# A change to a kernel

A Trainium2 kernel in raw Bass. Each change is traced through the code before it is run; then its result is given, and at the end why.

## The inputs

The reference program's inputs, by name, type and shape:

~~~text
x: float32 [8, 512, 256]
ctx_1024: float32 [8, 512, 256]
L0_attn_w_q: float32 [16, 64, 256]
L0_attn_w_k: float32 [16, 64, 256]
L0_attn_w_v: float32 [16, 64, 256]
L0_attn_w_o: float32 [1024, 256]
L0_xattn_Wq: float32 [256, 256]
L0_xattn_Wk: float32 [256, 256]
L0_xattn_Wv: float32 [256, 256]
L0_ffn_g1: float32 [256]
L0_ffn_g2: float32 [256]
L0_ffn_Wq: float32 [256, 256]
L0_ffn_Wkc: float32 [64, 256]
L0_ffn_Wvc: float32 [64, 256]
L0_ffn_Wo: float32 [256, 256]
L0_ffn_Wr: float32 [8, 256]
L0_ffn_expert_bias: float32 [8]
L0_ffn_sW1: float32 [256, 256]
L0_ffn_sW2: float32 [256, 256]
L0_ffn_sW3: float32 [256, 256]
L0_ffn_eW1: float32 [8, 256, 256]
L0_ffn_eW2: float32 [8, 256, 256]
L0_ffn_eW3: float32 [8, 256, 256]
~~~

## The kernel

This version passes the check below. Parts that the changes do not touch are left out, as marked.

~~~python
from contextlib import ExitStack
import numpy as np
import concourse.bass as bass
from concourse import mybir
F32 = mybir.dt.float32
F16 = mybir.dt.float16
BF16 = mybir.dt.bfloat16
ALU = mybir.AluOpType
ACT = mybir.ActivationFunctionType
AX = mybir.AxisListType
P = 128
T = 512
C = 256
CK = C // P
TT = T // P
WS = 16.0
LN_EPS = 1e-5
NEG = -1e30
def after(eng, sem, n):
    if n > 0:
        eng.wait_ge(sem, n)
class Names:
    def __init__(self, nc, mem, keep, prefix):
        self.nc, self.mem, self.keep, self.prefix = nc, mem, keep, prefix
    def sb(self, name, shape, dt):
        return self.mem.enter_context(self.nc.sbuf_tensor(f"{self.prefix}_{name}", shape, dt))
    def ps(self, name):
        return self.mem.enter_context(self.nc.psum_tensor(f"{self.prefix}_{name}", [P, T], F32))
    def sem(self, name):
        return self.keep.enter_context(self.nc.semaphore(f"{self.prefix}_{name}"))
def split_terms(w_hi, w_lo, x_hi, x_lo):
    return ((w_hi, x_hi), (w_lo, x_hi), (w_hi, x_lo))
class Consts:
    def __init__(self, nc, ctx):
        def sb(name, shape, dt):
            return ctx.enter_context(nc.sbuf_tensor(name, shape, dt))
# ... lines 37 to 42 left out
        self.ready = ctx.enter_context(nc.semaphore("consts_ready"))
# ... lines 44 to 52 left out
        eng.affine_select(out=self.mask_qk[:, :], in_=self.mask_qk[:, :], compare_op=ALU.is_ge, fill=NEG,
                          base=0, pattern=[[-1, P]], channel_multiplier=1).then_inc(self.ready, 1)
        eng.affine_select(out=self.mask_kq[:, :], in_=self.mask_kq[:, :], compare_op=ALU.is_ge, fill=NEG,
                          base=0, pattern=[[1, P]], channel_multiplier=-1).then_inc(self.ready, 1)
        eng.memset(self.neg_half[:, :], -0.5).then_inc(self.ready, 1)
def turned(eng, bank, x16, k):
    for kc in range(CK):
# ... lines 60 to 77 left out
    def load(self, eng, i):
        if i < len(self.chunks):
            after(eng, self.split_done, i + 1 - self.buffers)
            eng.dma_start(self.staged(i), self.chunks[i][0]).then_inc(self.landed[i % self.buffers], 16)
    def high(self, eng, i):
        _, hi, _, gain = self.chunks[i]
        eng.wait_ge(self.landed[i % self.buffers], 16 * (i // self.buffers + 1))
        eng.activation(hi, self.staged(i), ACT.Copy, scale=WS if gain is None else gain).then_inc(self.hi_done, 1)
    def low(self, eng, i):
        _, hi, lo, gain = self.chunks[i]
        eng.wait_ge(self.landed[i % self.buffers], 16 * (i // self.buffers + 1))
        eng.wait_ge(self.hi_done, i + 1)
        eng.scalar_tensor_tensor(out=lo, in0=self.staged(i), scalar=WS if gain is None else gain, in1=hi,
                                 op0=ALU.mult, op1=ALU.subtract).then_inc(self.split_done, 1)
def self_attention(nc, keep, mem, k, x_res, x_dram, wqk_dram, wv_dram, wo_dram, B):
    H, D = 16, 64
    GH = 4
# ... lines 95 to 99 left out
    sb, ps, sem = names.sb, names.ps, names.sem
# ... lines 101 to 132 left out
    RS = sb("RS", [P, T], F32)
    Y = sb("Y", [P, 2, T], F32)
# ... lines 135 to 137 left out
    pS = [ps("pS0"), ps("pS1")]
# ... lines 139 to 148 left out
    s_s, s_e, s_av = sem("scores"), sem("exp"), sem("av")
    s_ln, s_rc, s_y = sem("ln"), sem("recip"), sem("y")
    s_yh, s_yl = sem("yhi"), sem("ylo")
# ... lines 152 to 173 left out
        kc, at = SLOTS[sl][-1]
# ... lines 175 to 241 left out
        def weighted_values(u, i):
            j, sl = i // NS, i % NS
            eng.wait_ge(s_e, US * u + i + 1)
            if sl == 0:
                after(eng, s_y, GH * u + j - 1)
            if i == 0:
                eng.wait_ge(s_vout, 2 * u + 2)
            for kc, at in SLOTS[sl]:
                m = eng.matmul(pa[j % 2][:, P * kc:T], V[:, u % 2, kc, j, :], PR[:, i % 4, at:at + T - P * kc],
                               start=(kc == 0), stop=(kc == TT - 1))
            m.then_inc(s_av, 1)
# ... lines 253 to 360 left out
    def vector_program(eng):
# ... lines 362 to 421 left out
        for s in range(NU + 1):
# ... lines 423 to 428 left out
            for i in range(US):
# ... lines 430 to 440 left out
                first, rest = maxima_of(i)
# ... lines 442 to 524 left out
def cross_attention(nc, keep, mem, k, x_res, ctx_dram, scratch, wq_dram, wk_dram, wv_dram, B, spent):
    H, D = 16, 16
    GH = 4
    NG = H // GH
    NP = H // 2
# ... lines 530 to 535 left out
    sb, ps, sem = names.sb, names.ps, names.sem
# ... lines 537 to 559 left out
    YS = sb("YS", [P, T], F32)
# ... lines 561 to 565 left out
    pS = [ps("pS0"), ps("pS1")]
# ... lines 567 to 573 left out
    s_st, s_one = sem("stored"), sem("ones_placed")
# ... lines 575 to 578 left out
    s_s, s_e, s_av = sem("scores"), sem("exp"), sem("av")
# ... lines 580 to 614 left out
    def tensor_program(eng):
# ... lines 616 to 666 left out
        def scores(u, i):
# ... lines 668 to 676 left out
        def weighted_values(u, kc, half):
            b, g = u // NG, u % NG
            if half == 0:
                eng.wait_ge(s_e, SU * u + GH * (kc + 1))
                if kc == 0:
                    after(eng, s_ys, u)
                    eng.wait_ge(s_vo, 2 * b + 2)
            q = slice(half * HT, (half + 1) * HT)
            for j in range(GH):
                m = eng.matmul(pa[2 * D * j:2 * D * (j + 1), q], V[:, b % 2, kc, GH * g + j, :], PR[:, kc, j, q],
                               start=(kc == 0 and half == 0), stop=(kc == TT - 1), skip_group_check=True)
            if half == 1:
                m.then_inc(s_av, 1)
# ... lines 690 to 794 left out
    def scalar_program(eng):
# ... lines 796 to 818 left out
        def exponentials(u, i):
# ... lines 820 to 936 left out
    def gpsimd_program(eng):
# ... lines 938 to 950 left out
        def residual(u):
            b, g = u // NG, u % NG
            eng.wait_ge(s_ot, u + 1)
            xr = x_res[:, b * TT:(b + 1) * TT, g * GH * D:(g + 1) * GH * D]
# ... lines 955 to 1066 left out
def side_by_side(*threads):
    at = [next(t, None) for t in threads]
    while any(a is not None for a in at):
        n = min((a, i) for i, a in enumerate(at) if a is not None)[1]
# ... lines 1071 to 1078 stand in the diff
            for i, steps in enumerate(threads):
# ... lines 1080 to 1089 stand in the diff
                t = max(t, free.get(e, 0.0))
                self.at.setdefault((e, name), t)
                free[e] = t + us
                t += us + self.HOP
# ... lines 1094 to 1099 stand in the diff
    def enter_context(self, context):
        handle = self.stack.enter_context(context)
        self.handles.append(handle)
        return handle
class Group:
    def __init__(self, nc, n, first, count, ER):
        self.first, self.count = first, count
# ... lines 1107 to 1113 left out
        self.made = nc.dram_tensor(f"made{n}", [self.tiles * P, C], F32, kind="Internal").ap()
def moe_block(nc, keep, mem, k, x_res, out_dram, d, B):
    NE = 9
    ER = NE - 1
    n2 = max(1, B // 4)
    groups = [Group(nc, 0, 0, B - n2, ER), Group(nc, 1, B - n2, n2, ER)]
# ... lines 1120 to 1139 left out
def moe_attention(nc, keep, mem, k, x_res, d, B, groups, shared):
    H, D = 4, 64
    NE = 9
    ER = NE - 1
# ... lines 1144 to 1147 left out
    sb, ps, sem = names.sb, names.ps, names.sem
# ... lines 1149 to 1192 left out
    MR = sb("MR", [P, 2, 2, T], F16)
# ... lines 1194 to 1199 left out
    RS = sb("RS", [P, T], F32)
    Y = sb("Y", [P, 2, T], F32)
# ... lines 1202 to 1205 left out
    L, E = (sb(n, [P, TT, ER], F32) for n in ("L", "E"))
# ... lines 1207 to 1211 left out
    before = sb("before", [P, P], BF16)
    ones16 = sb("ones16", [P, P], BF16)
    RK = sb("RK", [P, TT, ER], F32)
# ... lines 1215 to 1232 left out
    pS = [ps("pS0"), ps("pS1")]
    pv, pu = ps("pv"), ps("pu")
# ... lines 1235 to 1237 left out
    s_m1, s_m2, s_m3, s_r1 = sem("m1"), sem("m2"), sem("m3"), sem("rms1")
    s_nhi, s_nlo, s_xt, s_xe = sem("nhi"), sem("nlo"), sem("xt"), sem("xe")
# ... lines 1240 to 1246 stand in the diff
    s_log, s_lm, s_rx, s_re, s_r = sem("logits"), sem("logits_max"), sem("router_in"), sem("router_exp"), sem("router_step")
    s_h1, s_th, s_a, s_h3, s_hh = sem("h1"), sem("tanh"), sem("a"), sem("h3"), sem("h")
    s_hhi, s_hlo, s_o, s_acc = sem("hhi"), sem("hlo"), sem("o"), sem("acc")
    s_hot, s_rk, s_rko, s_slot, s_idx = sem("hot"), sem("rank"), sem("rank_out"), sem("slots"), sem("sent_at")
# ... lines 1251 to 1253 left out
    TABLE_STEPS = 23
    def base_at(b):
        return b + (1 if b >= groups[1].first else 0)
    def group_of(b):
        return 1 if b >= groups[1].first else 0
    def group_end(b):
# ... lines 1260 to 1266 stand in the diff
                 (("NP2", b), [("NP1", b)] + of(("XR", b - 3), ("F3", b - 3)), [("POOL", 5.5)]),
                 (("N4", b), [("NP2", b)] + of(("XT", b - 1, 1)), [("ACT", 2.0), ("DVE", 1.2)])]
        front += [(("XT", b, h), [("N4", b)] + of(("NM", b - 1)), [("PE", 0.5), ("DVE", 0.7)]) for h in range(2)]
        front += [(("QK", b, 0), [("XT", b, 1)] + of(("S", b - 2, 7)), [("PE", 1.3), ("ACT", 0.6), ("DVE", 0.7)]),
                  (("QK", b, 1), [("XT", b, 1)], [("PE", 1.3), ("ACT", 0.6), ("DVE", 0.7)]),
                  (("QK", b, 2), [("QK", b, 0)], [("PE", 1.3), ("ACT", 0.6), ("DVE", 0.7)]),
                  (("V", b), [("QK", b, 1)] + of(("AV", b - 2, 7)), [("PE", 0.8), ("ACT", 0.4)])]
        front += [(("MX", b, i), [("MX", b, i - 1) if i else ("QK", b, 2), ("V", b)], [("PE", 0.3), ("DVE", 1.4)])
# ... lines 1275 to 1317 stand in the diff
        for b in range(B):
            yield from thread(b)
    def half(side):
        return slice(side * D, (side + 1) * D)
    def tensor_program(eng):
# ... lines 1323 to 1330 left out
        def front(b):
# ... lines 1332 to 1369 left out
            eng.transpose(pf[0][0:16, 0:P], NM[:, :], k.id32[:, :]).then_inc(s_nt, 1)
        def scores(b, i):
# ... lines 1372 to 1378 stand in the diff
                    r = half(side)
                    l, q = ((K[0][r, par, ks], Q[0][r, par, pair, :]), (K[1][r, par, ks], Q[0][r, par, pair, :]),
                            (K[0][r, par, ks], Q[1][r, par, pair, :]), (first_row[r, :], MR[r, par, pair, :]))[n]
                    if n == 0:
                        after(eng, s_e, 16 * b + 2 * i - 1 + side)
                    m = eng.matmul(pS[side][:, :], l, q, start=(n == 0), stop=(n == 3))
                    if n == 3:
                        m.then_inc(s_s, 1)
# ... lines 1387 to 1402 stand in the diff
        def all_scores(b):
            for i in range(8):
# ... lines 1405 to 1427 stand in the diff
            n = 0
            for kc in range(CK):
# ... lines 1430 to 1433 left out
        def back(b):
            for h in range(2):
                yield at("PE", "FT", b, h)
                eng.wait_ge((s_fhi, s_flo)[h], TT * (b + 1))
# ... lines 1438 to 1456 left out
            for h in range(2):
# ... lines 1458 to 1461 left out
                for tt in range(2):
                    t = 2 * h + tt
                    n = 0
                    for c in range(CK):
                        for l, r in split_terms(*(z[:, 0, c, :] for z in w2), *(z[:, c, t * P:(t + 1) * P] for z in H16)):
# ... lines 1467 to 1472 stand in the diff
            a = A16[:, :, :]
            eng.matmul(pb[1][:, 0:TT * ER], before[:, :], a.rearrange("p t e -> p (t e)"), start=True, stop=False,
# ... lines 1475 to 1480 left out
                m = eng.matmul(pb[1][:, TT * ER:(TT + 1) * ER], ones16[:, :], a[:, t, :], start=False, stop=(t == TT - 1),
                               skip_group_check=True)
# ... lines 1483 to 1489 stand in the diff
            eng.wait_ge(s_r1, b + 1)
            eng.wait_ge(s_xc, b + 1)
            after(eng, s_xt, 2 * b)
            for t in range(TT):
                eng.activation(n16[0][:, t, :], X[:, b % 3, t, :], ACT.Copy, scale=r1[:, t:t + 1]).then_inc(s_nhi, 1)
        def front(b):
# ... lines 1496 to 1505 left out
            eng.activation(V[:, b % 2, :, :], pf[1][:, 0:TT * D].rearrange("p (t d) -> p t d", t=TT), ACT.Copy,
                           scale=1 / WS).then_inc(s_vo, 1)
# ... lines 1508 to 1510 left out
            eng.activation(NMT[:, :], pf[0][0:16, 0:P], ACT.Copy).then_inc(s_ne, 1)
        def exponentials(b):
            for i in range(8):
                yield at("ACT", "S", b, i)
                for side in range(2):
                    eng.wait_ge(s_s, 16 * b + 2 * i + side + 1)
# ... lines 1517 to 1522 stand in the diff
                after(eng, s_y, 2 * b + pair)
                eng.activation(RS[:, :], pu[:, :], ACT.Ln).then_inc(s_ln, 1)
                eng.wait_ge(s_ln, 2 * b + pair + 1)
                eng.activation(RS[:, :], RS[:, :], ACT.Exp, scale=-1.0).then_inc(s_rc, 1)
                yield at("ACT", "YS", b, pair)
                eng.wait_ge(s_y, 2 * b + pair + 1)
                after(eng, s_wo, 2 * b)
                eng.activation(YT[0][:, pair, :], Y[:, pair, :], ACT.Copy).then_inc(s_yh, 1)
        def back(b):
# ... lines 1532 to 1539 left out
            for t in range(TT):
                eng.activation(N2[:, b % 2, t, 0, :], X[:, b % 3, t, :], ACT.Copy, scale=r2[:, t:t + 1]).then_inc(s_fhi, 1)
            for c in range(CK):
                yield at("ACT", "H1", b, c)
# ... lines 1544 to 1557 stand in the diff
        def splits():
            for n in range(ATT, NW):
                yield at("ACT", "SPLIT", n)
                weights.high(eng, n)
# ... lines 1562 to 1568 stand in the diff
            for t in range(TT):
# ... lines 1570 to 1583 left out
        def front(b):
# ... lines 1585 to 1595 left out
            for i in range(8):
                yield at("DVE", "MX", b, i)
                for side in range(2):
                    eng.wait_ge(s_mx, 16 * b + 2 * i + side + 1)
                    if i == 0 and side == 0:
# ... lines 1601 to 1617 stand in the diff
        def logits(b):
            eng.wait_ge(s_rt, b + 1)
            after(eng, s_re, 2 * b)
            eng.scalar_tensor_tensor(out=L[:, :, :], in0=pb[0][:, 0:TT * ER].rearrange("p (t e) -> p t e", t=TT),
                                     scalar=1 / WS, in1=bias[:, :].unsqueeze(1).to_broadcast([P, TT, ER]),
                                     op0=ALU.mult, op1=ALU.add).then_inc(s_log, 1)
            eng.wait_ge(s_log, b + 1)
            eng.tensor_reduce(M[:, :], L[:, :, :], AX.X, ALU.max).then_inc(s_lm, 1)
            eng.wait_ge(s_lm, b + 1)
            eng.tensor_tensor(L[:, :, :], L[:, :, :], wide(M[:, :]), ALU.subtract).then_inc(s_rx, 1)
        def route_softmax(b):
            eng.wait_ge(s_re, 2 * b + 1)
            eng.tensor_reduce(R[:, :], E[:, :, :], AX.X, ALU.add).then_inc(s_r, 1)
            eng.wait_ge(s_r, NR * b + 1)
            eng.reciprocal(R[:, :], R[:, :]).then_inc(s_r, 1)
            eng.wait_ge(s_r, NR * b + 2)
            eng.tensor_tensor(E[:, :, :], E[:, :, :], wide(R[:, :]), ALU.mult).then_inc(s_r, 1)
            eng.wait_ge(s_r, NR * b + 3)
        def route_top2(b):
            for t in range(TT):
                i = eng.max(M8[:, t, :], E[:, t, :])
            i.then_inc(s_r, 1)
            eng.wait_ge(s_r, NR * b + 4)
            for t in range(TT):
                i = eng.max_index(I8[:, t, :], M8[:, t, :], E[:, t, :])
            i.then_inc(s_r, 1)
            eng.tensor_tensor(M[:, :], M8[:, :, 1], M8[:, :, 0], ALU.subtract).then_inc(s_rx, 1)
            eng.wait_ge(s_r, NR * b + 5)
            eng.tensor_copy(IF[:, :, :], I8[:, :, 0:2]).then_inc(s_r, 1)
            eng.wait_ge(s_r, NR * b + 6)
            after(eng, s_rk, b)
            eng.tensor_tensor(hot[:, b, :, :, :], iota[:, :].unsqueeze(1).unsqueeze(1).to_broadcast([P, 2, TT, ER]),
                              IF[:, :, :].rearrange("p t n -> p n t").unsqueeze(3).to_broadcast([P, 2, TT, ER]),
                              ALU.is_equal).then_inc(s_hot, 1)
            eng.wait_ge(s_hot, 2 * b + 1)
            eng.tensor_tensor(A16[:, :, :], hot[:, b, 0, :, :], hot[:, b, 1, :, :], ALU.add).then_inc(s_hot, 1)
        def route_weights(b):
            eng.wait_ge(s_re, 2 * b + 2)
            eng.tensor_scalar(R[:, :], G[:, :], 1.0, WS, ALU.add, ALU.mult).then_inc(s_r, 1)
            eng.wait_ge(s_r, NR * b + 7)
            eng.reciprocal(weight[:, b, 0, :], R[:, :]).then_inc(s_r, 1)
            eng.wait_ge(s_r, NR * b + 8)
            eng.tensor_tensor(weight[:, b, 1, :], weight[:, b, 0, :], G[:, :], ALU.mult).then_inc(s_r, 1)
# ... lines 1661 to 1674 left out
        def table(n):
# ... lines 1676 to 1679 left out
            steps = TABLE_STEPS * n
# ... lines 1681 to 1721 left out
        def back(b):
            yield at("DVE", "F3", b)
            for t in range(TT):
                eng.wait_ge(s_fhi, TT * b + t + 1)
                eng.scalar_tensor_tensor(out=N2[:, b % 2, t, 1, :], in0=X[:, b % 3, t, :], scalar=r2[:, t:t + 1],
                                         in1=N2[:, b % 2, t, 0, :], op0=ALU.mult, op1=ALU.subtract).then_inc(s_flo, 1)
# ... lines 1728 to 1734 left out
            for c in range(CK):
                yield at("DVE", "H1", b, c)
# ... lines 1737 to 1754 stand in the diff
                eng.wait_ge(s_xr, b + 1)
# ... lines 1756 to 1761 stand in the diff
                yield at("DVE", "TB", b)
                table(group_end(b))
        def splits():
            for n in range(ATT, NW):
                yield at("DVE", "SPLIT", n)
                weights.low(eng, n)
        eng.memset(ones32[:, :], 1.0).then_inc(s_pre, 1)
        eng.memset(ones16[:, :], 1.0).then_inc(s_pre, 1)
        eng.memset(MR[:, :, :, :].rearrange("p a b t -> p (a b t)").bitcast(F32), 0.0).then_inc(s_pre, 1)
        eng.memset(shared["zero_rows"][:, :], 0.0).then_inc(s_pre, 1)
        eng.wait_ge(s_g, 32)
        eng.tensor_scalar(gw[:, :, :], gg[:, :, :], WS, None, ALU.mult).then_inc(s_gw, 1)
        eng.wait_ge(s_gw, 1)
        for n in range(ATT):
# ... lines 1776 to 1782 stand in the diff
            eng.wait_ge(s_ve, b + 1)
# ... lines 1784 to 1786 left out
            eng.tensor_tensor(m1[:, :], mv[:, :, 1], rs[:, :], ALU.mult).then_inc(s_m1, 1)
            eng.wait_ge(s_m1, b + 1)
            eng.tensor_tensor(m2[:, :], m1[:, :], rs[:, :], ALU.mult).then_inc(s_m2, 1)
# ... lines 1790 to 1800 left out
        def adds(b):
            for j in range(4):
                yield at("POOL", "AD", b, j)
                eng.wait_ge(s_av, 8 * b + 2 * j + 1)
# ... lines 1805 to 1811 stand in the diff
                eng.tensor_tensor(YT[1][:, pair, :], Y[:, pair, :], YT[0][:, pair, :], ALU.subtract).then_inc(s_yl, 1)
        def back(b):
            yield at("POOL", "NP3", b)
            eng.wait_ge(s_sq, TT * (b + 1))
            eng.tensor_scalar(ms[:, :], ssq[:, :], 1 / C, RMS_EPS, ALU.mult, ALU.add).then_inc(s_ms, 1)
# ... lines 1817 to 1820 left out
            xr = x_res[:, b * TT:(b + 1) * TT, :]
            eng.tensor_tensor(xr, xr, X[:, b % 3, :, :], ALU.add).then_inc(s_xr, 1)
            for c in range(CK):
# ... lines 1824 to 1834 stand in the diff
                                           in_=N2[:, b % 2, t, :, :].rearrange("p a c -> p (a c)"),
# ... lines 1836 to 1854 left out
        eng.affine_select(out=before[:, :], in_=before[:, :], compare_op=ALU.is_gt, fill=0.0, base=0,
                          pattern=[[1, P]], channel_multiplier=-1).then_inc(s_pre, 1)
        eng.wait_ge(s_pre, 14)
        eng.affine_select(out=upto[:, :, :], in_=upto[:, :, :], compare_op=ALU.is_ge, fill=0.0, base=0,
# ... lines 1859 to 1865 stand in the diff
        for i in range(weights.buffers):
            weights.load(eng, i)
# ... lines 1868 to 1874 left out
        def front(b):
# ... lines 1876 to 1888 left out
def moe_experts(nc, keep, mem, k, x_res, out_dram, B, groups, shared):
    NE = 9
    ER = NE - 1
    names = Names(nc, mem, keep, "e")
    sb, sem = names.sb, names.sem
    def banks(name, n):
        return mem.enter_context(nc.psum_tensor(f"e_{name}", [P, n, T], F32))
    w13, w2, weight, made_at = shared["w13"], shared["w2"], shared["weight"], shared["made_at"]
    s_sent = shared["sent"]
    XB, GB, GS = 3, 8, 4
    xr = sb("xr", [P, XB, 2, 2 * C], F16)
    xt = sb("xt", [P, 2, 2, 2, CK, P], F16)
    TH = sb("TH", [P, 2, 2, C], F32)
    H16 = [sb(f"H16_{n}", [P, 2, 2, C], F16) for n in ("hi", "lo")]
    ht = sb("ht", [P, 2, 2, 2, CK, P], F16)
    eo = sb("eo", [P, 2, 2, C], F32)
# ... lines 1905 to 1909 left out
    s_tail, s_ld = sem("tails"), [sem(f"loaded{n}") for n in range(XB)]
    s_xt, s_xe, s_h, s_th, s_a, s_hh = sem("xt"), sem("xe"), sem("h"), sem("tanh"), sem("a"), sem("hh")
    s_hi, s_lo, s_ht, s_he, s_o, s_eo = sem("hi"), sem("lo"), sem("ht"), sem("he"), sem("o"), sem("eo")
    s_st = [sem("stored0"), sem("stored1")]
    s_ga, s_cmb, s_out = [sem("gathered0"), sem("gathered1")], sem("combined"), sem("out")
    pairs = [(n, q) for n, g in enumerate(groups) for q in range(g.tiles // 2)]
    NP = len(pairs)
# ... lines 1917 to 1925 left out
    def row(n, what, j):
        o = (0, groups[n].tiles)[what] + j
        return shared["table"][n][0:1, o:o + 1]
    def tensor_program(eng):
        expert = {}
        def turn_rows(p):
            eng.wait_ge(s_ld[p % XB], 32 * (p // XB + 1))
            after(eng, s_xe, p)
            for h in range(2):
                for c in range(4):
                    o = (h * 4 + c) * P
                    m = eng.transpose(pX[:, 0, :].bitcast(F16)[:, o:o + P], xr[:, p % XB, h, c * P:(c + 1) * P], k.id16[:, :])
            m.then_inc(s_xt, 1)
        def hidden(p):
            n, q = pairs[p]
            eng.wait_ge(s_xe, p + 1)
            after(eng, s_hh, p - 1)
            for h in range(2):
                e = expert[p, h] = eng.value_load(row(n, 0, 2 * q + h), min_val=0, max_val=ER - 1) + 1
                i = 0
                for kc in range(CK):
                    for x, ww in ((0, 0), (0, 1), (1, 0)):
                        m = eng.matmul(pH[p % 2][:, h, :], xt[:, p % 2, h, x, kc, :],
                                       w13[ww][:, kc, bass.ds(e, 1), :].rearrange("p a f -> p (a f)"), start=(i == 0), stop=(i == 5))
                        i += 1
            m.then_inc(s_h, 1)
        def turn_hidden(p):
            eng.wait_ge(s_hi, p + 1)
            eng.wait_ge(s_lo, p + 1)
# ... lines 1955 to 1961 left out
        def make(p):
            eng.wait_ge(s_he, p + 1)
            after(eng, s_eo, p - 1)
            for h in range(2):
                e = expert[p, h]
                i = 0
                for c in range(CK):
                    for x, ww in ((0, 0), (0, 1), (1, 0)):
                        m = eng.matmul(pO[p % 2][:, 0, h * C:(h + 1) * C], ht[:, p % 2, h, x, c, :],
                                       w2[ww][:, bass.ds(e, 1), c, :].rearrange("p a f -> p (a f)"), start=(i == 0), stop=(i == 5))
                        i += 1
            m.then_inc(s_o, 1)
        turn_rows(0)
        for p in range(NP + 2):
            if p < NP:
                hidden(p)
            if 1 <= p <= NP:
# ... lines 1979 to 1983 left out
    def scalar_program(eng):
# ... lines 1985 to 1989 left out
        def tanh(p):
            eng.wait_ge(s_h, p + 1)
            after(eng, s_lo, p - 1)
            eng.activation(TH[:, p % 2, :, :], pH[p % 2][:, :, 0:C], ACT.Tanh, scale=0.5 / WS).then_inc(s_th, 1)
        def high(p):
            eng.wait_ge(s_hh, p + 1)
            after(eng, s_ht, p - 1)
            eng.activation(H16[0][:, p % 2, :, :], TH[:, p % 2, :, :], ACT.Copy).then_inc(s_hi, 1)
        def made_out(p):
            n, q = pairs[p]
            eng.wait_ge(s_o, p + 1)
            after(eng, s_st[p % 2], 16 * (p // 2))
            eng.activation(eo[:, p % 2, :, :].rearrange("p h c -> p (h c)"), pO[p % 2][:, 0, :], ACT.Copy).then_inc(s_eo, 1)
        rows_out(0)
        for p in range(NP + 2):
            if p < NP:
                tanh(p)
            if p + 1 < NP:
                rows_out(p + 1)
            if p < NP:
                high(p)
            if p >= 2:
                made_out(p - 2)
    def vector_program(eng):
        def activate(p):
            eng.wait_ge(s_th, p + 1)
            eng.scalar_tensor_tensor(out=TH[:, p % 2, :, :], in0=TH[:, p % 2, :, :], scalar=1.0, in1=pH[p % 2][:, :, 0:C],
                                     op0=ALU.add, op1=ALU.mult).then_inc(s_a, 1)
            eng.wait_ge(s_a, p + 1)
            eng.scalar_tensor_tensor(out=TH[:, p % 2, :, :], in0=pH[p % 2][:, :, C:2 * C], scalar=0.5 / WS ** 2,
                                     in1=TH[:, p % 2, :, :], op0=ALU.mult, op1=ALU.mult).then_inc(s_hh, 1)
# ... lines 2021 to 2065 left out
    def sync_program(eng):
# ... lines 2067 to 2073 left out
        def load(p):
            n, q = pairs[p]
            if p == firsts[n]:
                last = groups[n].first + groups[n].count - 1
                for b in (last - 1, last):
                    eng.wait_ge(s_sent[b % 2], 128 * (b // 2 + 1))
                eng.wait_ge(s_tail, 16 * (ER + 1) * 2)
            after(eng, s_xt, p - XB + 1)
            for h in range(2):
                r = eng.value_load(row(n, 1, 2 * q + h), min_val=0, max_val=groups[n].dump)
                eng.dma_start(xr[:, p % XB, h, :], groups[n].sent[bass.ds(r, P), :]).then_inc(s_ld[p % XB], 16)
        def store(p):
            n, q = pairs[p]
            eng.wait_ge(s_eo, p + 1)
            eng.dma_start(groups[n].made[2 * q * P:2 * (q + 1) * P, :].rearrange("(h p) c -> p h c", p=P),
                          eo[:, p % 2, :, :]).then_inc(s_st[p % 2], 16)
        def store_out(b):
            eng.wait_ge(s_cmb, 2 * TT * (b + 1))
            eng.dma_start(out_dram[:, b * TT:(b + 1) * TT, :], x_res[:, b * TT:(b + 1) * TT, :]).then_inc(s_out, 16)
        eng.wait_ge(shared["tabled"], 2)
        tails(0)
        tails(1)
        for p in range(XB):
            load(p)
        for p in range(NP):
            if p + XB < NP:
                load(p + XB)
            store(p)
        for b in range(B):
            store_out(b)
        eng.wait_ge(s_out, 16 * B)
    with nc.Block() as block:
        block.sync(sync_program)
# ... lines 2107 to 2110 left out
def decoder_layer(nc, B, d, out):
    rows = "(n p) c -> p n c"
    scratch = nc.dram_tensor("q_k_parts", [4, C, T], F16, kind="Internal").ap()
    with ExitStack() as keep:
        k = Consts(nc, keep)
        x_res = keep.enter_context(nc.sbuf_tensor("x_res", [P, B * TT, C], F32))
# ... lines 2117 to 2124 left out
def kernel(**inputs):
# ... lines 2126 to 2136 left out
    B = a["x"].shape[0]
# ... lines 2138 to 2160 left out
~~~

## The check

Each version is built for the chip and then run in the instruction-level simulator with its race detector on. The run must end, and the outputs must be finite and agree with the reference within bounds. A version can fail by a data race, a semaphore race, a deadlock, NaN or inf, wrong values, a read of memory that it has not written, or a refusal by the build. The simulator fills memory that was never written with NaN and refuses most reads of bytes that still belong to an earlier tile. The race detector takes semaphore waits and drains, with what follows from them, as order. Queue order serves between TensorE's matmuls and transposes, except in the row-tile case below; on another engine it does not order a compute instruction's write after an earlier compute instruction's read, whatever the distance. It also counts as data races, when nothing orders them, two engines on one PSUM bank and 32-partition quadrant, reads included; two matmuls from different row tiles of one tiling mode into one bank and quadrant; and two Pool instructions in which different Q7 cores both read or both write the same 16 partitions, the cores being counted from each operand's start partition. A wait on an engine's compute instruction covers its earlier compute instructions. Most reads of SBUF or PSUM bytes last written under another tensor's name are refused, padding included.

## Change 1, to the kernel above

~~~diff
--- before.py
+++ after.py
@@ -1071,8 +1071,10 @@
         at[n] = next(threads[n], None)
 class Plan:
     HOP = 0.2
+    WEIGHT = 0.01
     def __init__(self, threads):
         self.at, ended, free = {}, {}, {}
+        behind = self.work_behind(threads)
         heads, begun = [0] * len(threads), [0.0] * len(threads)
         while True:
             ready = []
@@ -1080,10 +1082,11 @@
                 if heads[i] < len(steps):
                     name, before, passes = steps[heads[i]]
                     if all(n in ended for n in before):
-                        ready.append((max(begun[i], free.get(passes[0][0], 0.0), *(ended[n] for n in before)), i))
+                        t = max(begun[i], free.get(passes[0][0], 0.0), *(ended[n] for n in before))
+                        ready.append((t - self.WEIGHT * behind[name], t, i))
             if not ready:
                 break
-            t, i = min(ready)
+            _, t, i = min(ready)
             name, before, passes = threads[i][heads[i]]
             begun[i] = t
             for e, us in passes:
@@ -1094,6 +1097,26 @@
             ended[name] = t
             heads[i] += 1
         assert heads == [len(steps) for steps in threads]
+    def work_behind(self, threads):
+        own = {name: sum(us + self.HOP for _, us in passes) for steps in threads for name, _, passes in steps}
+        then = {name: [] for name in own}
+        for steps in threads:
+            for n, (name, before, _) in enumerate(steps):
+                for x in before:
+                    then[x].append((name, own[x]))
+                if n:
+                    then[steps[n - 1][0]].append((name, 0.0))
+        behind = {}
+        for first in own:
+            stack = [first]
+            while stack:
+                rest = [n for n, _ in then[stack[-1]] if n not in behind]
+                if rest:
+                    stack += rest
+                else:
+                    name = stack.pop()
+                    behind[name] = max([own[name]] + [behind[n] + us for n, us in then[name]])
+        return behind
 class Stage:
     def __init__(self, stack):
         self.stack, self.handles = stack, []
@@ -1240,7 +1263,7 @@
     s_qk, s_hi, s_lo, s_v, s_vo = sem("qk"), sem("hi"), sem("lo"), sem("v"), sem("v_out")
     s_mx, s_red, s_nt, s_ne, s_nd = sem("mx"), sem("red"), sem("nm_turned"), sem("nm_out"), sem("nm_placed")
     s_s, s_e, s_av, s_ln, s_rc, s_y = sem("scores"), sem("exp"), sem("av"), sem("ln"), sem("recip"), sem("y")
-    s_ad, s_pu = sem("exp_added"), sem("exp_sums")
+    s_ad, s_pu, s_pc = sem("exp_added"), sem("exp_sums"), sem("pair_copied")
     s_yh, s_yl, s_wo, s_x1 = sem("yhi"), sem("ylo"), sem("wo"), sem("x1")
     s_sq, s_ms, s_r2, s_fhi, s_flo, s_xr = (sem(n) for n in ("squares", "ms", "rms2", "fhi", "flo", "xres"))
     s_ft, s_fe, s_rt = sem("ft"), sem("fT"), sem("router")
@@ -1260,7 +1283,7 @@
         return next((n for n, g in enumerate(groups) if b == g.first + g.count - 1), None)
     def of(*names):
         return [n for n in names if n[1] >= 0]
-    norm, front, scores, values, back, splits = [], [], [], [], [], []
+    norm, front, scores, values, sums, back, route, splits = ([] for _ in range(8))
     for b in range(B):
         norm += [(("N1", b), of(("NP2", b - 1)), [("DVE", 2.6)]),
                  (("NP1", b), [("N1", b)], [("POOL", 2.9)]),
@@ -1275,43 +1298,43 @@
                   for i in range(8)]
         front += [(("NM", b), [("MX", b, 7)], [("PE", 0.4), ("ACT", 0.3)]),
                   (("MR", b), [("NM", b)] + of(("S", b - 2, 7)), [("SP", 2.6)])]
-        scores += [(("S", b, i), [("S", b, i - 1), *([("PU", b, i // 2 - 2)] if i >= 4 else of(("PU", b - 1, i // 2 + 2)))]
-                    if i else [("MR", b), *of(("WO", b - 1, 1))], [("PE", 0.95), ("ACT", 1.25)]) for i in range(8)]
+        scores += [(("S", b, i), [("S", b, i - 1) if i else ("MR", b), *of(("S", b - 1, 7)),
+                                  *(of(("PU", b - 1, i // 2 + 2)) if i < 4 else [("PU", b, i // 2 - 2)])],
+                    [("PE", 0.95), ("ACT", 1.25)]) for i in range(8)]
         for pair in range(2):
-            for j in (2 * pair, 2 * pair + 1):
-                for i in (2 * j, 2 * j + 1):
-                    values += [(("AV", b, i), [("S", b, i)] + of(("NORM", b - 1 + pair, 1 - pair)), [("PE", 0.95)])]
-            for j in (2 * pair, 2 * pair + 1):
-                values += [(("PU", b, j), [("AD", b, j)], [("PE", 0.95)])]
-            values += [(("NORM", b, pair), [("PU", b, 2 * pair + 1)], [("ACT", 3.8), ("DVE", 0.7)]),
-                       (("YS", b, pair), [("NORM", b, pair)], [("ACT", 0.65), ("POOL", 1.2)])]
-        values += [(("WO", b, h), [("YS", b, 1), ("S", b, 7)], [("PE", 1.3), ("DVE", 0.7)]) for h in range(2)]
+            values += [(("AV", b, i), [("S", b, i)] + ([("PC", b)] if pair else of(("WO", b - 1, 0))), [("PE", 0.95)])
+                       for i in range(TT * pair, TT * (pair + 1))]
+            if pair == 0:
+                values += [(("PC", b), [("AV", b, TT - 1)] + of(("YS", b - 1, 0)), [("ACT", 0.6)])]
+            sums += [(("PU", b, j), [("AD", b, j)] + ([("NORM", b, 0)] if pair else of(("WO", b - 1, 1))), [("PE", 0.95)])
+                     for j in (2 * pair, 2 * pair + 1)]
+            sums += [(("NORM", b, pair), [("PU", b, 2 * pair + 1)] + ([] if pair else [("PC", b)]), [("ACT", 3.8), ("DVE", 0.7)]),
+                     (("YS", b, pair), [("NORM", b, pair)], [("ACT", 0.65), ("POOL", 1.2)])]
+        sums += [(("WO", b, h), [("YS", b, 1)], [("PE", 1.3), ("DVE", 0.7)]) for h in range(2)]
         back += [(("F1", b), [("WO", b, 1)], [("ACT", 2.4)]),
                  (("NP3", b), [("F1", b)], [("POOL", 1.4)]),
-                 (("F3", b), [("NP3", b)] + of(("SC", b - 2)), [("ACT", 2.0), ("DVE", 1.2)]),
+                 (("F3", b), [("NP3", b)] + of(("SC", b - 2, TT - 1)), [("ACT", 2.0), ("DVE", 1.2)]),
                  (("XR", b), [("NP3", b)], [("POOL", 2.4)]),
                  (("FT", b, 0), [("F3", b)] + of(("O", b - 1, 1)), [("PE", 0.5), ("DVE", 0.7)]),
                  (("FT", b, 1), [("F3", b)] + of(("RK", b - 1)), [("PE", 0.5), ("DVE", 0.7)]),
                  (("RT", b), [("FT", b, 0), ("FT", b, 1)], [("PE", 0.6), ("DVE", 0.8)]),
                  (("H1", b, 0), [("FT", b, 1), ("SPLIT", SHARED - 1)], [("PE", 1.3), ("ACT", 0.6), ("DVE", 0.7)]),
-                 (("H1", b, 1), [("RT", b)], [("PE", 1.3), ("ACT", 0.6), ("DVE", 0.7)]),
-                 (("R1", b), [("RT", b)], [("ACT", 0.3), ("DVE", 1.0)]),
-                 (("H3", b, 0), [("H1", b, 0)], [("PE", 1.3), ("DVE", 0.7), ("ACT", 0.65), ("POOL", 1.2)]),
-                 (("H3", b, 1), [("H1", b, 1)], [("PE", 1.3), ("DVE", 0.7), ("ACT", 0.65), ("POOL", 1.2)]),
-                 (("R2", b), [("R1", b)] + of(("RK", b - 1)), [("DVE", 4.0)]),
-                 (("R3", b), [("R2", b)], [("ACT", 0.3), ("DVE", 0.7)]),
-                 (("O", b, 0), [("H3", b, 0), ("H3", b, 1), ("XR", b)], [("PE", 1.3), ("DVE", 0.7)]),
-                 (("O", b, 1), [("H3", b, 0), ("H3", b, 1), ("XR", b)], [("PE", 1.3), ("DVE", 0.7)]),
-                 (("RK", b), [("R2", b), ("O", b, 0)], [("PE", 0.4), ("DVE", 1.5)]),
-                 (("SC", b), [("RK", b), ("F3", b)], [("POOL", 8.5)])]
+                 (("H1", b, 1), [("RT", b)], [("PE", 1.3), ("ACT", 0.6), ("DVE", 0.7)])]
+        back += [(("H3", b, c), [("H1", b, c)], [("PE", 1.3), ("DVE", 0.7), ("ACT", 0.65), ("POOL", 1.2)]) for c in range(CK)]
+        back += [(("O", b, h), [("H3", b, 0), ("H3", b, 1), ("XR", b)], [("PE", 1.3), ("DVE", 0.7)]) for h in range(2)]
+        route += [(("R1", b), [("RT", b)], [("ACT", 0.3), ("DVE", 1.0)]),
+                  (("R2", b), [("R1", b)] + of(("RK", b - 1)), [("DVE", 4.0)]),
+                  (("R3", b), [("R2", b)], [("ACT", 0.3), ("DVE", 0.7)]),
+                  (("RK", b), [("R2", b), ("O", b, 0)], [("PE", 0.4), ("DVE", 1.5)])]
+        route += [(("SC", b, t), [("RK", b), ("F3", b)], [("POOL", 2.1)]) for t in range(TT)]
         if group_end(b) is not None:
-            back += [(("TB", b), [("RK", b)], [("DVE", 9.0)])]
+            route += [(("TB", b), [("RK", b)], [("DVE", 9.0)])]
     adds = [(("AD", b, j), [("AV", b, 2 * j), ("S", b, 2 * j + 1)], [("POOL", 2.4)]) for b in range(B) for j in range(4)]
     for n in range(ATT, NW):
         late = n - SHARED
         behind = ("MX", 0, min(n - ATT, 7)) if late < 0 else ("S", min(1 + late // 3, B - 1), 2 * (late % 3))
         splits += [(("SPLIT", n), [behind], [("ACT", 1.2), ("DVE", 1.25)])]
-    plan = Plan([back, values, adds, scores, front, norm, splits])
+    plan = Plan([back, route, sums, values, adds, scores, front, norm, splits])
     def at(engine, *name):
         return plan.at[engine, name]
     def over(thread):
@@ -1372,7 +1395,6 @@
             pair, kc, par = i // TT, i % TT, b % 2
             if i == 0:
                 eng.wait_ge(s_nd, 32 * (b + 1))
-                after(eng, s_x1, 2 * b)
             ks = slice(kc * P, (kc + 1) * P)
             for n in range(4):
                 for side in range(2):
@@ -1387,16 +1409,20 @@
         def weighted_values(b, i):
             pair, kc, par = i // TT, i % TT, b % 2
             eng.wait_ge(s_e, 16 * b + 2 * i + 2)
-            if kc == 0:
+            if i == 0:
                 eng.wait_ge(s_vo, b + 1)
-                after(eng, s_y, 2 * b + pair)
+                after(eng, s_x1, 2 * b - 1)
+            elif i == TT:
+                eng.wait_ge(s_pc, b + 1)
             for side in range(2):
                 m = eng.matmul(pv[half(side), :], V[:, par, kc, :], PR[:, i % 4, side, :], start=(kc == 0), stop=(kc == TT - 1))
             m.then_inc(s_av, 1)
-        def sums(b, j):
+        def exp_sums(b, j):
             eng.wait_ge(s_ad, 4 * b + j + 1)
-            if j % 2 == 0:
-                after(eng, s_ln, 2 * b + j // 2)
+            if j == 0:
+                after(eng, s_x1, 2 * b)
+            elif j == 2:
+                eng.wait_ge(s_ln, 2 * b + 1)
             for side in range(2):
                 m = eng.matmul(pu[half(side), :], ones32[:, :], PR[:, 2 * j % 4, side, :], start=(j % 2 == 0), stop=(j % 2 == 1))
             m.then_inc(s_pu, 1)
@@ -1405,23 +1431,23 @@
                 yield at("PE", "S", b, i)
                 scores(b, i)
         def values(b):
-            for pair in range(2):
-                for i in range(TT * pair, TT * (pair + 1)):
-                    yield at("PE", "AV", b, i)
-                    weighted_values(b, i)
-                for j in (2 * pair, 2 * pair + 1):
-                    yield at("PE", "PU", b, j)
-                    sums(b, j)
+            for i in range(8):
+                yield at("PE", "AV", b, i)
+                weighted_values(b, i)
+        def sums(b):
+            for j in range(4):
+                yield at("PE", "PU", b, j)
+                exp_sums(b, j)
             for h in range(2):
                 yield at("PE", "WO", b, h)
-                eng.wait_ge(s_e, 16 * (b + 1))
+                eng.wait_ge(s_y, 2 * b + 2)
                 eng.wait_ge(s_yl, 2 * b + 2)
                 for tt in range(2):
                     t = 2 * h + tt
                     n = 0
                     for pr in range(2):
                         for l, r in split_terms(*(z[:, pr, :] for z in w["wo"]), *(z[:, pr, t * P:(t + 1) * P] for z in YT)):
-                            m = eng.matmul(pS[h][:, tt * C:(tt + 1) * C], r, l, start=(n == 0), stop=(n == 5))
+                            m = eng.matmul((pv, pu)[h][:, tt * C:(tt + 1) * C], r, l, start=(n == 0), stop=(n == 5))
                             n += 1
                 m.then_inc(s_wo, 1)
         def up_half(out, c, o, signal):
@@ -1467,6 +1493,7 @@
                             m = eng.matmul(pb[1 - h][:, tt * C:(tt + 1) * C], r, l, start=(n == 0), stop=(n == 5))
                             n += 1
                 m.then_inc(s_o, 1)
+        def route(b):
             yield at("PE", "RK", b)
             eng.wait_ge(s_hot, 2 * b + 2)
             eng.wait_ge(s_acc, 2 * b + 1)
@@ -1483,7 +1510,7 @@
             m.then_inc(s_rk, 1)
         eng.wait_ge(s_pre, NPRE)
         eng.wait_ge(weights.split_done, ATT)
-        side_by_side(over(back), over(values), over(all_scores), over(front))
+        side_by_side(over(back), over(route), over(sums), over(values), over(all_scores), over(front))
     def scalar_program(eng):
         def norm(b):
             yield at("ACT", "N4", b)
@@ -1517,6 +1544,11 @@
                     after(eng, s_pu, 4 * b + i // 2 - 1)
                     eng.activation(PR[:, i % 4, side, :], pS[side][:, :], ACT.Exp, scale=SCALE).then_inc(s_e, 1)
         def values(b):
+            yield at("ACT", "PC", b)
+            eng.wait_ge(s_av, 8 * b + TT)
+            after(eng, s_yl, 2 * b)
+            eng.activation(Y[:, 0, :], pv[:, :], ACT.Copy).then_inc(s_pc, 1)
+        def sums(b):
             for pair in range(2):
                 yield at("ACT", "NORM", b, pair)
                 eng.wait_ge(s_pu, 4 * b + 2 * (pair + 1))
@@ -1544,14 +1576,15 @@
                 eng.wait_ge(s_h1, 2 * b + c + 1)
                 after(eng, s_hlo, 2 * b)
                 eng.activation(TH[:, c, :], pb[1 - c][:, :], ACT.Tanh, scale=0.5 / WS).then_inc(s_th, 1)
-            yield at("ACT", "R1", b)
-            eng.wait_ge(s_rx, 2 * b + 1)
-            eng.activation(E[:, :, :], L[:, :, :], ACT.Exp).then_inc(s_re, 1)
             for c in range(CK):
                 yield at("ACT", "H3", b, c)
                 eng.wait_ge(s_hh, 2 * b + c + 1)
                 after(eng, s_o, 2 * b)
                 eng.activation(H16[0][:, c, :], TH[:, c, :], ACT.Copy).then_inc(s_hhi, 1)
+        def route(b):
+            yield at("ACT", "R1", b)
+            eng.wait_ge(s_rx, 2 * b + 1)
+            eng.activation(E[:, :, :], L[:, :, :], ACT.Exp).then_inc(s_re, 1)
             yield at("ACT", "R3", b)
             eng.wait_ge(s_rx, 2 * b + 2)
             eng.activation(G[:, :], M[:, :], ACT.Exp).then_inc(s_re, 1)
@@ -1562,7 +1595,7 @@
         eng.wait_ge(s_gw, 1)
         for n in range(ATT):
             weights.high(eng, n)
-        side_by_side(over(back), over(values), over(exponentials), over(front), over(norm), splits())
+        side_by_side(over(back), over(route), over(sums), over(values), over(exponentials), over(front), over(norm), splits())
     def vector_program(eng):
         def norm(b):
             yield at("DVE", "N1", b)
@@ -1601,17 +1634,21 @@
                         after(eng, s_nt, b)
                     c = side * 2 * TT + i
                     eng.tensor_reduce(NM[:, c:c + 1], pf[side][:, :], AX.X, ALU.max, negate=True).then_inc(s_red, 1)
-        def values(b):
+        def sums(b):
             for pair in range(2):
                 yield at("DVE", "NORM", b, pair)
                 eng.wait_ge(s_rc, 2 * b + pair + 1)
-                after(eng, s_yl, 2 * b)
-                eng.tensor_tensor(Y[:, pair, :], pv[:, :], RS[:, :], ALU.mult).then_inc(s_y, 1)
+                if pair == 0:
+                    eng.wait_ge(s_pc, b + 1)
+                    eng.tensor_tensor(Y[:, 0, :], Y[:, 0, :], RS[:, :], ALU.mult).then_inc(s_y, 1)
+                else:
+                    after(eng, s_yl, 2 * b)
+                    eng.tensor_tensor(Y[:, 1, :], pv[:, :], RS[:, :], ALU.mult).then_inc(s_y, 1)
             for h in range(2):
                 yield at("DVE", "WO", b, h)
                 eng.wait_ge(s_wo, 2 * b + h + 1)
                 xr = X[:, b % 3, 2 * h:2 * h + 2, :]
-                eng.scalar_tensor_tensor(out=xr, in0=pS[h][:, :].rearrange("p (t c) -> p t c", t=2), scalar=1 / WS,
+                eng.scalar_tensor_tensor(out=xr, in0=(pv, pu)[h][:, :].rearrange("p (t c) -> p t c", t=2), scalar=1 / WS,
                                          in1=xr, op0=ALU.mult, op1=ALU.add).then_inc(s_x1, 1)
         def wide(x):
             return x.unsqueeze(2).to_broadcast([P, TT, ER])
@@ -1737,18 +1774,12 @@
                 eng.wait_ge(s_th, 2 * b + c + 1)
                 eng.scalar_tensor_tensor(out=TH[:, c, :], in0=TH[:, c, :], scalar=1.0, in1=pb[1 - c][:, :], op0=ALU.add,
                                          op1=ALU.mult).then_inc(s_a, 1)
-            yield at("DVE", "R1", b)
-            route_softmax(b)
             for c in range(CK):
                 yield at("DVE", "H3", b, c)
                 eng.wait_ge(s_h3, 2 * b + c + 1)
                 eng.wait_ge(s_a, 2 * b + c + 1)
                 eng.scalar_tensor_tensor(out=TH[:, c, :], in0=pb[1 - c][:, :], scalar=0.5 / WS ** 2, in1=TH[:, c, :],
                                          op0=ALU.mult, op1=ALU.mult).then_inc(s_hh, 1)
-            yield at("DVE", "R2", b)
-            route_top2(b)
-            yield at("DVE", "R3", b)
-            route_weights(b)
             for h in range(2):
                 yield at("DVE", "O", b, h)
                 eng.wait_ge(s_o, 2 * b + h + 1)
@@ -1756,6 +1787,13 @@
                 xr = x_res[:, b * TT + 2 * h:b * TT + 2 * h + 2, :]
                 eng.scalar_tensor_tensor(out=xr, in0=pb[1 - h][:, :].rearrange("p (t c) -> p t c", t=2), scalar=1 / WS,
                                          in1=xr, op0=ALU.mult, op1=ALU.add).then_inc(s_acc, 1)
+        def route(b):
+            yield at("DVE", "R1", b)
+            route_softmax(b)
+            yield at("DVE", "R2", b)
+            route_top2(b)
+            yield at("DVE", "R3", b)
+            route_weights(b)
             yield at("DVE", "RK", b)
             ranks(b)
             if group_end(b) is not None:
@@ -1776,7 +1814,7 @@
             weights.low(eng, n)
         eng.wait_ge(s_pre, NPRE)
         eng.wait_ge(s_bias, 16)
-        side_by_side(over(back), over(values), over(front), over(norm), splits())
+        side_by_side(over(back), over(route), over(sums), over(front), over(norm), splits())
     def gpsimd_program(eng):
         def norm(b):
             yield at("POOL", "NP1", b)
@@ -1805,7 +1843,7 @@
                 eng.wait_ge(s_e, 16 * b + 4 * j + 4)
                 both = PR[:, 2 * j % 4, :, :]
                 eng.tensor_tensor(both, both, PR[:, (2 * j + 1) % 4, :, :], ALU.add).then_inc(s_ad, 1)
-        def values(b):
+        def sums(b):
             for pair in range(2):
                 yield at("POOL", "YS", b, pair)
                 eng.wait_ge(s_yh, 2 * b + pair + 1)
@@ -1824,11 +1862,13 @@
                 yield at("POOL", "H3", b, c)
                 eng.wait_ge(s_hhi, 2 * b + c + 1)
                 eng.tensor_tensor(H16[1][:, c, :], TH[:, c, :], H16[0][:, c, :], ALU.subtract).then_inc(s_hlo, 1)
-            yield at("POOL", "SC", b)
+        def route(b):
             g = group_of(b)
-            eng.wait_ge(s_idx, b + 1)
-            eng.wait_ge(s_flo, TT * (b + 1))
             for t in range(TT):
+                yield at("POOL", "SC", b, t)
+                if t == 0:
+                    eng.wait_ge(s_idx, b + 1)
+                    eng.wait_ge(s_flo, TT * (b + 1))
                 for n in range(2):
                     eng.indirect_dma_start(out=groups[g].sent[:, :],
                                            out_offset=bass.IndirectOffsetOnAxis(ap=sent_at[:, b % 2, n, t:t + 1], axis=0),
@@ -1859,7 +1899,7 @@
                           pattern=[[1, ER], [-1, ER]], channel_multiplier=0).then_inc(s_pre, 1)
         eng.wait_ge(s_pre, 15)
         eng.sem_inc(s_pre, 1)
-        side_by_side(over(back), over(values), over(adds), over(norm))
+        side_by_side(over(back), over(route), over(sums), over(adds), over(norm))
     def sync_program(eng):
         eng.dma_start(gg[:, 0, :], d["g1"]).then_inc(s_g, 16)
         eng.dma_start(gg[:, 1, :], d["g2"]).then_inc(s_g, 16)
~~~

### Trace

1. The diff, hunk by hunk.
 - `Plan`: picks by `t - WEIGHT*behind`; `work_behind` is added.
 - New semaphore `s_pc`.
 - Step lists: `sums` leaves `values`, `route` leaves `back`; PC is new; WO and PU dependencies change; SC becomes four steps.
 - `scores`: the `s_x1` wait goes (banks `pS`).
 - `weighted_values`: waits on `s_x1` 2b-1 and `s_pc`; bank `pv`.
 - `exp_sums`: waits on `s_x1` 2b and `s_ln`; bank `pu`.
 - WO: writes `pv`, `pu` instead of `pS`; waits on `s_y`.
 - ACT: copies `pv` to `Y[:, 0]`. DVE: multiplies `Y[:, 0]` in place and reads `pv` for pair 1; WO reads `pv`, `pu`.
 - Pool and the `route` threads: only order moves, SC per t.

2. Banks `pS`. Does `scores` still need the removed wait? WO no longer touches `pS`. Only score matmuls and the exponentials remain. `after(eng, s_e, 16 * b + 2 * i - 1 + side)` at b=1, i=0, side 0 asks 15, which is the exponential of (0, 7, 0): the 15th. Side 1 asks 16. At i=7, b=0, side 1 it asks 14, the exponential (6, 1). Closed.

3. Bank `pv`. Writers in order: AV 0..3, AV 4..7, WO 0.
 - AV 4 waits `s_pc` >= b+1; PC waits `s_av` >= 8b+4, so the copy reads four finished products and is done before the bank restarts.
 - WO 0 waits `s_y` >= 2b+2, the DVE read of `pv` for pair 1.
 - AV(b+1, 0) waits `s_x1` >= 2b+1, the read by DVE of WO 0 in batch b. For b=0 the count is -1 and `after` skips it.
 The two 64-partition halves are column tiles in separate quadrants with K=128, so no row tiles meet. Closed, apart from who orders AV 7 before the pair 1 read (step 6).

4. Bank `pu`. PU 0 waits `s_x1` >= 2b (WO 1 of batch b-1 read). PU 2 waits `s_ln` >= 2b+1, the first Ln's read. WO 1 follows `s_y` 2b+2, which follows `s_rc`, `s_ln` and the second Ln. The VectorE reads in WO have one PSUM input and X in SBUF, legal by the Trainium skill's PSUM page. Closed.

5. `Y`. PC writes `Y[:, 0]` after `s_yl` >= 2b, that is, both Pool subtractions of batch b-1. Those came after `s_yh`, so ACT's own reads of Y are covered too. DVE waits `s_pc` >= b+1 and `s_rc`, then works in place and signals `s_y`. `Y[:, 1]` keeps `after(eng, s_yl, 2 * b)`. `RS` is rewritten only after `s_y` 2b+pair. First reads of `Y[:, 0]` follow the copy, under the same name. Closed.

6. Order on TensorE between AV and PU. Formerly all four AV of a pair preceded its PU by program order. Now they are separate threads, merged by planned time. Which waits relied on that?
 - `after(eng, s_pu, 4 * b + i // 2 - 1)` protects slot `i % 4` of PR. For i=5, b=0 it asks 1, PU 0. Slot 1 was read by AV 1. AD 0 waits only `s_av` >= 8b+1, AV 0. So AV 1 is protected only if it is issued before PU 0.
 - DVE's pair 1 read of `pv` waits `s_rc`, hence `s_pu` 4b+4; AD 3 waits `s_av` 8b+7. By `s_pu` and `s_av` at these counts, AV 7 is covered only if issued before PU 3.
 No semaphore closes either.

7. Does the plan ever issue them the other way? AV(b, 1) is eligible once S(b, 1) ended and AV 0 began. PU(b, 0) needs AD(b, 0), which itself needs S(b, 1) and AV 0 ended, then 2.4 + 0.2 on Pool, and WO(b-1, 1). So PU 0 is eligible at least 2.6 later. To flip, PE must be filled by higher-ranked steps for all that time. The bonus is 0.01 per microsecond, so tens of microseconds of work behind shift a choice by less than one; a 2.6 gap cannot be jumped unless PE is continuously busy. On ties, PU 0 leads AV 1: through S 4 to S 7 it has 1.15 + 10.4 behind, against 3.75 + 1.15 + 5.2 for AV 1 through AD 1 and S 6. Steps that could outrank AV 1 are QK 0 and QK 1 of the next batch (1.3 each) and one score (0.95), 3.55 together. A flip needs them all eligible exactly as AV 0 ends, with Pool free at once. Possible, not shown.

8. AV 7 of the last batch has only 1.15 behind and loses every tie. After S 7, the remaining PE work includes PU 2 and back steps of the previous batch, which have ACT or DVE passes of their own. A gap before AD 3 ends is likely. For earlier batches AV 7 inherits the work behind the next AV 0.

9. Deadlock: do planned dependencies cover the new waits? PC waits `s_yl` 2b while the plan names only YS(b-1, 0); AV(b, 0) depends on WO(b-1, 0), which depends on YS(b-1, 1), so it is covered. AV 4 has PC; PU 2 has NORM 0; PU 0 has WO(b-1, 1); S has PU(b-1, 2) and PU(b-1, 3) for i = 0 and 2, matching `s_pu` 4b-1 and 4b. `work_behind` pushes successors before popping; a name on the stack twice is recomputed alike, and the graph is acyclic. Closed.

10. `route`. `logits(b+1)` waits `s_re` >= 2b+2, the G exponential of R3(b), so M, L and the `s_rx` order hold. FT(b+1, 1) depends on RK(b), which keeps RT after R2 on DVE. RK may now precede O 1 on PE, but RK uses `pb[1]` after `s_acc` 2b+1, and O 1 uses `pb[0]`. Table steps still follow `ranks`. The bank waits of `up_half` are left out. SC waits `s_idx` and `s_flo` at t=0, which covers t=1..3 on the same queue. Closed on the printed lines.

11. Weighing. No fault is certain on every schedule. The riskiest access is the reuse of an odd PR slot by the exponential after `s_pu`, with the last `pv` read beside it; what holds them is planned order with a 2.6 lead, not a semaphore. If it flips, the result is a data race. The lead makes a pass the likelier forecast.

Verdict before the run: it passes the check (chance of passing: 62 in 100).

### Result

The version failed with a data race.

~~~text
PsumBankConflict: PSUM bank conflict (core 0): DVE READ(f_pv) and the earlier PE WRITE(f_pv) both use PSUM bank 4, partitions 0-31, and nothing orders them: the earlier instruction is PE instruction #8849 and engine DVE is only synchronized with PE instructions through #8848.
Prior Instruction I-24621 :  PE Matmult wait:S[f_exp]>=32 out=[dt.float32@f_pv_set:[[512, 64], [1, 512]]] in=[dt.float32@f_PR_set+3072:[[4096, 128], [1, 512]], dt.float32@f_V_set+448:[[512, 128], [1, 64]]] start_tensor_calc=False stop_tensor_calc=True tile_size=(128, 64) tile_position=(0, 0) 
Current Instruction I-22907 : DVE TensorTensor wait:S[f_ylo]>=2 out=[dt.float32@f_Y_set+512:[[1024, 128], [1, 512]]] in=[dt.float32@f_pv_set:[[512, 128], [1, 512]], dt.float32@f_RS_set:[[512, 128], [1, 512]]] op=AluOpType.mult  update:S[f_y]++1
~~~

## Trying a fix

Step 6 found it. PE's `wait:S[f_exp]>=32` is AV 7, b=1 (16+14+2); DVE's `S[f_ylo]>=2` is pair 1. PE #8849 lies beyond the synchronized #8848. PU j must follow AV 2j+1 in the plan, which also guards PR's odd slots.

~~~diff
--- before.py
+++ after.py
@@ -1307,5 +1307,6 @@
             if pair == 0:
                 values += [(("PC", b), [("AV", b, TT - 1)] + of(("YS", b - 1, 0)), [("ACT", 0.6)])]
-            sums += [(("PU", b, j), [("AD", b, j)] + ([("NORM", b, 0)] if pair else of(("WO", b - 1, 1))), [("PE", 0.95)])
+            sums += [(("PU", b, j), [("AD", b, j), ("AV", b, 2 * j + 1)] + ([("NORM", b, 0)] if pair else of(("WO", b - 1, 1))),
+                      [("PE", 0.95)])
                      for j in (2 * pair, 2 * pair + 1)]
             sums += [(("NORM", b, pair), [("PU", b, 2 * pair + 1)] + ([] if pair else [("PC", b)]), [("ACT", 3.8), ("DVE", 0.7)]),
~~~

PU 3 is now issued after AV 7, so the existing chain `s_pu`, `s_ln`, `s_rc` covers the last `pv` write; PU 0 likewise covers AV 1 for PR. The dependency adds no cycle and no semaphore wait. The risk is a second fault behind this one, such as a left-out bank wait that relied on the old `back` order, or a queue order changed by the shifted plan. Chance of passing: 77 in 100.

The patched version passed the check.

The pass confirms that planning AV 2j+1 before PU j removes the reported conflict; the patched version was not run on a chip. It cures the fault through TensorE queue order and the existing `s_pu` chain. It gives up PU j overtaking AV 2j+1, though PU 0 may still precede AV 2. `sums` on DVE has no direct `s_av` wait, so it still relies on the plan.

## Why change 1 failed

The deciding rule is the check's: a wait on an engine's compute instruction covers its earlier compute instructions, not those issued later. Before the change one generator `values` issued all four AV of a pair before its PU, so `s_pu` covered them. The Trainium skill's PSUM page calls overlapping accesses a hardware error. On a chip (not run) AV 7's waits are already met and Ln and Exp come between, so overlap is improbable, yet no semaphore excludes it.

The trace in hindsight. Step 6 reached the fault: AV 7 is "covered only if issued before PU 3". Step 8 dropped it with "A gap before AD 3 ends is likely", without a count, and step 11 turned AV 1's 2.6 lead into a pass. Step 11 also ranked the PR slot as the riskiest access, ahead of the `pv` read that failed.

At equal planned times the printed plan favours PU 3. Through NORM, YS and WO it has at least 1.15+4.9+2.25+2.4 = 10.7 behind it, in the last batch against 1.15 for AV 7; with a next batch it exceeds by at least 10.7 the share AV 7 inherits from `("AV", b+1, 0)`. AV 7 also stands before `("V", b+2)`, which gives it 1.15+1.6+16.8+1.1+2.8 = 23.45 up to S(b+2, 0), where PU 3 has 10.7+1.15+2.6+1.15+10.4 = 26.0. On a busy PE PU 3 can therefore go first once AD 3 ends, and FT, RT, H1, H3 and O of the previous batch can fill PE meanwhile. Which steps did so is not printed.

Step 7's list of steps that could outrank AV 1 is too short. `("V", b + 1)` has 1.6+16.8+1.1+2.8 = 22.3 up to S(b+1, 0) and outranks it too, so 3.55 is not a bound.

Step 6 overstates the PR case with "only if it is issued before PU 0": the exponential waits `s_s` too, so AV 1 is also covered when it is issued before that score matmul. The patched version orders AV 1 before PU 0, so its pass does not show whether that slot was ever at fault.

To carry over. When one generator is split into threads merged by planned times, list each cross-engine access that leaned on the old issue order and check that some wait covers it in every order that the plan may give. Where none does, add a semaphore wait, or a plan edge that puts the access ahead of an instruction already waited on. A lead in planned time is not an order.
